# A change to a kernel

A Trainium2 kernel in raw Bass. Each change is traced through the code before it is run; then its result is given, and at the end why.

## The inputs

From the reference program:

~~~python
kernel_name = 'mk_macaron_d1_jaxref_r8_8bfac5'
~~~

The reference program's inputs, by name, type and shape:

~~~text
L0_attn_x: float32 [2, 1024, 128]
L0_attn_W_attn: float32 [128, 384]
L0_attn_b_attn: float32 [384]
L0_attn_W_proj: float32 [128, 128]
L0_attn_b_proj: float32 [128]
L0_attn_score_gain: float32 []
L0_ffn_gate_w: float32 [128, 8]
L0_ffn_gate_bias: float32 [8]
L0_ffn_w_gate: float32 [8, 128, 64]
L0_ffn_w_up: float32 [8, 128, 64]
L0_ffn_w_down: float32 [8, 64, 128]
L0_ffn_sw_gate: float32 [128, 128]
L0_ffn_sw_up: float32 [128, 128]
L0_ffn_sw_down: float32 [128, 128]
~~~

## The kernel

This version passes the check below. Parts that the changes do not touch are left out, as marked.

~~~python
from contextlib import ExitStack
import concourse.bass as bass
from concourse import mybir
F32 = mybir.dt.float32
BF16 = mybir.dt.bfloat16
ALU = mybir.AluOpType
ACT = mybir.ActivationFunctionType
P = 128
B, T, C = 2, 1024, 128
N_HEAD = 16
D = C // N_HEAD
N = B * T
NT = N // P
SPAN = 512
NSPAN = N // SPAN
TPS = SPAN // P
E, I = 8, 64
NCH = E * I // P
HCH = NCH + 1
EPS = 1e-5
PARTS = 3
G = 4
NQUAD = B * N_HEAD // G
QPB = NQUAD // B
NB = T // P
ROUNDS = [(0, None), (1, 7), (2, 6), (3, 5), (4, None)]
NR = len(ROUNDS)
STEPS = NR * G
HB = B * N_HEAD
QUARTERS = P // HB
QT = T // QUARTERS
HEAD_ROW = [N_HEAD, 0]
def width(block):
    return T - block * P
def tile_blocks(r):
    main, extra = ROUNDS[r]
    out = [(main, main * P, main * P)]
    if extra is not None:
        out.append((extra, 0, extra * P))
    return out
def tile_low(r):
    main, extra = ROUNDS[r]
    return 0 if extra is not None else main * P
def bank_pieces(lo, hi):
    return [(a, b) for a, b in ((lo, min(hi, SPAN)), (max(lo, SPAN), hi)) if a < b]
def upper_by_vector(r, g):
    return g % 2 == 1 and (r, g) != (2, 3)
def square_by_gpsimd(r, g):
    return not (g == G - 1 and r in (1, 3))
TILE_BANKS = [0, 1, 2, 4, 0, 5, 1, 2, 3, 5, 6, 0,
              2, 3, 4, 6, 0, 1, 3, 4, 5, 0, 1, 2,
              4, 5, 0, 2, 6, 3, 0, 5, 1, 6, 0, 3,
              2, 1, 5, 0, 4, 2, 5, 6, 0, 2, 3, 4,
              6, 0, 1, 2, 3, 4, 5, 6]
ACC_BANK = 7
HALF_ROWS = 16
def half_weights(w, half):
    return w[:, HALF_ROWS * (1 - half):HALF_ROWS * (1 - half) + 32]
def tile_units():
    banks = iter(TILE_BANKS)
    units = []
    for r in range(NR):
        for g in range(G):
            if r == NR - 1:
                units += [("lower", r, g, 1, next(banks)), ("upper", r, g, 1, next(banks))]
            else:
                units += [("lower", r, g, half, next(banks)) for half in (0, 1)]
                first = next(banks)
                units += [("upper", r, g, half, first + half) for half in (0, 1)]
    return units
class Chain:
    def __init__(self, engine, sem):
        self.engine, self.sem, self.n = engine, sem, 0
    def __call__(self, instruction):
        self.n += 1
        instruction.then_inc(self.sem, 1)
        self.engine.wait_ge(self.sem, self.n)
def build(nc, x_in, w_attn, b_attn, w_proj, b_proj, score_gain, gate_w, gate_bias,
          w_gate, w_up, w_down, sw_gate, sw_up, sw_down, out):
    ctx = ExitStack()
    with ctx:
        def sb(name, shape, dt=F32):
            return ctx.enter_context(nc.sbuf_tensor(name, shape, dt))
        def sem(name):
            return ctx.enter_context(nc.semaphore(name))
        m = type("Memory", (), {})()
        m.X = sb("X", [P, NT, C])
        m.xnT = sb("xnT", [P, N])
        m.WG = sb("WG", [P, HCH * P])
        m.WU = sb("WU", [P, HCH * P])
        m.WD = sb("WD", [P, HCH, C])
        m.WA = sb("WA", [P, 3 * C])
        m.WP = sb("WP", [P, C])
        m.gw = sb("gw", [P, 32])
        m.gb = sb("gb", [P, E])
        m.bqk = sb("bqk", [P, 2])
        m.bv = sb("bv", [P, C])
        m.bp = sb("bp", [P, C])
        m.gain = sb("gain", [P, 1])
        m.slope = sb("slope", [P, 2])
        m.ident = sb("ident", [P, P])
        m.identb = sb("identb", [P, P], BF16)
        m.sel = sb("sel", [P, NCH * P], BF16)
        m.ones_rows = sb("ones_rows", [P, 48])
        m.V = sb("V", [P, NQUAD, NB, G * D])
        m.upper = sb("upper", [P, NB, (B + 2) * N_HEAD])
        m.den = [sb(f"den{i}", [P, QT]) for i in range(B)]
        m.low = [sb(f"low{i}", [P, QT]) for i in range(B)]
        m.stats = sb("stats", [P, NT, 6])
        m.mv = sb("mv", [P, NT, 2])
        m.eps = sb("eps", [P, 1])
        m.table = sb("table", [P, 8])
        m.spread = sb("spread", [P, QUARTERS, B, N_HEAD * D])
        m.pick = sb("pick", [P, 2, 2, HB])
        m.Q = [sb(f"Q{i}", [P, G, T], BF16) for i in range(2)]
        m.K = [sb(f"K{i}", [P, G, T], BF16) for i in range(2)]
        m.masks = sb("masks", [P, NR - 1, T], BF16)
        m.Vq = sb("Vq", [P, NB, G, 48])
        m.arena = sb("arena", [P, 28 * 1024 + SPAN])
        m.bank = ctx.enter_context(nc.psum_tensor("bank", [P, 8 * SPAN], F32))
        m.psum = [m.bank[:, 2 * i * SPAN:2 * (i + 1) * SPAN] for i in range(4)]
        q_dram = nc.dram_tensor("q_parts", [B * N_HEAD, PARTS * D, T], BF16, kind="Internal").ap()
        k_dram = nc.dram_tensor("k_parts", [B * N_HEAD, PARTS * D, T], BF16, kind="Internal").ap()
        att_dram = nc.dram_tensor("att", [B * N_HEAD, 32, SPAN], F32, kind="Internal").ap()
        m.gate_loaded = sem("gate_loaded")
        m.shared_loaded, m.experts_loaded = sem("shared_weights_loaded"), sem("expert_weights_loaded")
        m.down_loaded, m.attention_loaded = sem("down_weights_loaded"), sem("attention_weights_loaded")
        m.operands_zeroed, m.attention_made = sem("operands_zeroed"), sem("attention_constants")
        m.parts_stored = sem("parts_stored")
        m.qk_loaded = [sem("qk_loaded0"), sem("qk_loaded1")]
        m.first_heads_loaded = sem("first_heads_loaded")
        start = Start(nc, m, sem, x_in, gate_w, gate_bias)
        f1_norm = layer_norm(nc, m, sem, "f1", Arena(m, NORM_AT), None, NSPAN)
        project = Project(nc, m, sem, layer_norm(nc, m, sem, "qkv", Arena(m, NORM_AT), None, NSPAN), q_dram, k_dram)
        weights = (w_attn, b_attn, w_proj, b_proj, score_gain, w_gate, w_up, w_down, sw_gate, sw_up, sw_down)
        first = First(nc, m, sem, start, f1_norm, project)
        layer(nc, m, sem, first, lambda sp: load_weights(m, sp, *weights), q_dram, k_dram, att_dram, out)
NORM_WORDS = NT * (C + 3)
NORM_AT = 10 * 1024
class Arena:
    def __init__(self, m, at=0):
        self.flat, self.at = m.arena, at
    def take(self, n, dt=F32):
        words = n if dt == F32 else n // 2
        view = self.flat[:, self.at:self.at + words]
        self.at += words
        assert self.at <= self.flat.shape[1], self.at
        return view if dt == F32 else view.bitcast(dt)
ATTENTION_DMAS = 7
def load_weights(m, sp, w_attn, b_attn, w_proj, b_proj, score_gain, w_gate, w_up, w_down, sw_gate, sw_up, sw_down):
    row = lambda v: v.rearrange("(a n) -> a n", a=1)
    by_h = lambda v: v.rearrange("h (e i) -> h e i", e=E)
    for dst, src in ((m.WG[:, E * I:], sw_gate), (m.WU[:, E * I:], sw_up)):
        sp.dma_start(dst, src).then_inc(m.shared_loaded, 16)
    for dst, src in ((by_h(m.WG[:, 0:E * I]), w_gate.rearrange("e h i -> h e i")),
                     (by_h(m.WU[:, 0:E * I]), w_up.rearrange("e h i -> h e i"))):
        sp.dma_start(dst, src).then_inc(m.experts_loaded, 16)
    for dst, src in ((m.WD[:, NCH, :], sw_down),
                     (m.WD[:, 0:NCH, :], w_down.rearrange("(c e) i h -> (e i) c h", e=E // NCH))):
        sp.dma_start(dst, src).then_inc(m.down_loaded, 16)
    for dst, src in ((m.WA[:, :], w_attn), (m.WP[:, :], w_proj),
                     (m.bqk[:, 0:1], b_attn[0:C].rearrange("(p a) -> p a", a=1)),
                     (m.bqk[:, 1:2], b_attn[C:2 * C].rearrange("(p a) -> p a", a=1)),
                     (m.bv[:, :], row(b_attn[2 * C:3 * C]).to_broadcast([P, C])),
                     (m.bp[:, :], row(b_proj).to_broadcast([P, C])),
                     (m.gain[:, :], score_gain.to_broadcast([P, 1]))):
        sp.dma_start(dst, src).then_inc(m.attention_loaded, 16)
    sp.wait_ge(m.attention_loaded, 16 * ATTENTION_DMAS)
class Start:
    def __init__(self, nc, m, sem, x_in, gate_w, gate_bias):
        self.nc, self.m = nc, m
        self.x_v = x_in.rearrange("b (n p) c -> p (b n) c", p=P)
        self.gate_w, self.gate_bias = gate_w, gate_bias
        self.x_loaded, self.made = [sem(f"x_loaded{i}") for i in range(NSPAN)], sem("constants_made")
        self.gw_zeroed, self.stats_ready = sem("gw_zeroed"), sem("x_stats")
    def sync(self, sp):
        for i in range(NSPAN):
            t = slice(i * TPS, (i + 1) * TPS)
            sp.dma_start(self.m.X[:, t, :], self.x_v[:, t, :]).then_inc(self.x_loaded[i], 16)
    def scalar(self, act):
        nc, m = self.nc, self.m
        act.wait_ge(self.gw_zeroed, 1)
        act.dma_start(m.gw[:, 0:E], self.gate_w).then_inc(m.gate_loaded, 16)
        act.dma_start(m.gb[:, :], self.gate_bias.rearrange("(a n) -> a n", a=1).to_broadcast([P, E]))\
            .then_inc(m.gate_loaded, 16)
        act.wait_ge(self.made, 1)
        nc.scalar.activation(m.table[:, 0:1], m.eps[:, :], ACT.Sqrt)
    def gpsimd(self, pool):
        nc, m, made = self.nc, self.m, self.made
        nc.gpsimd.memset(m.gw[:, :], 0.0).then_inc(self.gw_zeroed, 1)
        nc.gpsimd.memset(m.eps[:, :], EPS).then_inc(made, 1)
        nc.gpsimd.memset(m.ident[:, :], 0.0).then_inc(made, 1)
        nc.gpsimd.memset(m.identb[:, :], 0.0).then_inc(made, 1)
        nc.gpsimd.memset(m.sel[:, :], 0.0).then_inc(made, 1)
        link = Chain(pool, made)
        link.n = 4
        for t in (m.ident, m.identb):
            pool.wait_ge(made, 4)
            link(nc.gpsimd.affine_select(out=t[:, :], in_=t[:, :], compare_op=ALU.not_equal, fill=1.0,
                                         base=0, pattern=[[-1, P]], channel_multiplier=1))
        for part in range(PARTS):
            link(nc.gpsimd.affine_select(out=m.sel[:, :], in_=m.sel[:, :], compare_op=ALU.not_equal,
                                         fill=1.0, base=-E * part, pattern=[[-1, E], [0, I]],
                                         channel_multiplier=1))
    READY = 4 + 2 + PARTS
    def moments(self, dve, i, norm):
        dve.wait_ge(self.x_loaded[i], 16)
        span_stats(self.nc, self.m, i, self.stats_ready)
        span_moments(self.nc, self.m, dve, i, self.stats_ready).then_inc(norm.moments_ready, 1)
def attention_constants(nc, m, pool):
    zeroed, made = m.operands_zeroed, m.attention_made
    for t in (*m.Q, *m.K):
        nc.gpsimd.memset(t[64:P, :, :].rearrange("p g t -> p (g t)").bitcast(F32), 0.0).then_inc(zeroed, 1)
    pool.wait_ge(zeroed, 4)
    nc.gpsimd.memset(m.ones_rows[:, :], 0.0).then_inc(made, 1)
    nc.gpsimd.memset(m.spread[:, :, :, :], 0.0).then_inc(made, 1)
    nc.gpsimd.memset(m.Vq[:, :, :, :], 0.0).then_inc(made, 1)
    nc.gpsimd.memset(m.masks[:, :, :], 1.0).then_inc(made, 1)
    nc.gpsimd.memset(m.pick[:, :, :, :], 0.0)
    nc.gpsimd.memset(m.upper[:, :, :], 0.0)
    for b in range(B):
        nc.gpsimd.memset(m.den[b][:, :], 1.0)
        nc.gpsimd.memset(m.low[b][:, :], 0.0)
    link = Chain(pool, made)
    link.n = 4
    pool.wait_ge(made, 4)
    link(nc.gpsimd.memset(m.ones_rows[:, HALF_ROWS + D + 1:HALF_ROWS + D + 2], 1.0))
    link(nc.gpsimd.memset(m.Vq[:, :, :, HALF_ROWS + D:HALF_ROWS + D + 1], 1.0))
    for n in range(QUARTERS):
        last = nc.gpsimd.affine_select(out=m.spread[:, n], in_=m.spread[:, n], compare_op=ALU.not_equal,
                                       fill=1.0, base=-HB * n - HEAD_ROW[0],
                                       pattern=[[HEAD_ROW[0] - HEAD_ROW[1], B], [-1, N_HEAD], [0, D]],
                                       channel_multiplier=1)
    for half in range(2):
        nc.gpsimd.affine_select(out=m.pick[:, half], in_=m.pick[:, half], compare_op=ALU.not_equal, fill=1.0,
                                base=32 * (HEAD_ROW[B - 1] + N_HEAD - G) - HALF_ROWS * half - D,
                                pattern=[[-1, 2], [-32, HB]], channel_multiplier=1)
    for r in range(NR - 1):
        for blk, col, seq in tile_blocks(r):
            d = m.masks[:, r, col:col + P]
            last = nc.gpsimd.affine_select(out=d, in_=d, compare_op=ALU.is_ge, fill=0.0, base=0,
                                           pattern=[[1, P]], channel_multiplier=-1)
    link(last)
    for n in range(QUARTERS):
        link(nc.gpsimd.memset(m.den[B - 1][n * HB:n * HB + N_HEAD, :], 0.0))
ATTENTION_MADE = 4 + 2 + 1 + QUARTERS
def span_stats(nc, m, i, stats_ready):
    for k in range(TPS):
        t = bass.ds(i * TPS + k, 1)
        last = nc.vector.bn_stats(m.stats[:, t, :].rearrange("p a k -> p (a k)"),
                                  m.X[:, t, :].rearrange("p a c -> p (a c)"))
    last.then_inc(stats_ready, 1)
def span_moments(nc, m, dve, i, stats_ready):
    dve.wait_ge(stats_ready, i + 1)
    for t in range(i * TPS, (i + 1) * TPS):
        last = nc.vector.bn_aggr(m.mv[:, t, :], m.stats[:, t, :])
    return last
# ... lines 258 to 281 left out
def norm_root(nc, m, s, act, part=0):
    t = s.parts[part]
    nc.scalar.activation(s.std[:, t], m.mv[:, t, 1], ACT.Sqrt, bias=m.eps[:, 0:1]).then_inc(s.std_ready, 1)
def norm_last_tile(nc, m, s, act, i):
    t = (i + 1) * TPS - 1
    part = [t < p.stop for p in s.parts].index(True)
    act.wait_ge(s.rstd_ready, 2 * part + 2)
    nc.scalar.activation(s.xn[:, t, :], m.X[:, t, :], ACT.Identity, bias=s.shift[:, t:t + 1],
                         scale=s.rstd[:, t:t + 1]).then_inc(s.xn_ready_a, 1)
def norm_take(nc, m, s, act, i):
    act.wait_ge(s.xt_ready, i + 1)
    nc.scalar.activation(m.xnT[:, i * SPAN:(i + 1) * SPAN], s.banks[i % len(s.banks)], ACT.Copy)\
        .then_inc(s.xnT_ready, 1)
# ... lines 295 to 305 left out
def load_quad(nc, m, sp, q_dram, k_dram, q, buf, heads=None, done=None):
    heads, done = heads or range(G), done or m.qk_loaded[buf]
    some = slice(heads.start, heads.stop)
    rows = lambda v, lo, hi: v[bass.ds(q * G + heads.start, len(heads)), lo * D:hi * D, :].rearrange("h r t -> r h t")
    for turn in range(PARTS):
        at = turn * PARTS
        sp.dma_start(m.Q[buf][at * D:(at + PARTS) * D, some, :], rows(q_dram, 0, PARTS)).then_inc(done, 16)
        for lo, hi in ((turn, PARTS), (0, turn)):
            if lo < hi:
                sp.dma_start(m.K[buf][at * D:(at + hi - lo) * D, some, :], rows(k_dram, lo, hi)).then_inc(done, 16)
                at += hi - lo
LOAD_DMAS = 3 * PARTS - 1
FIRST_HEADS = 2
# ... lines 319 to 335 left out
    def rows(self, w, i, bank):
        n = "qk".index(w)
        return self.nc.tensor.matmul(bank, self.m.WA[:, n * C:(n + 1) * C], self.m.xnT[:, i * SPAN:(i + 1) * SPAN],
                                     start=True, stop=True)
    def values(self, i, bank):
        for k in range(TPS):
            t = i * TPS + k
            last = self.nc.tensor.matmul(bank[:, k * P:(k + 1) * P], self.m.xnT[:, t * P:(t + 1) * P],
                                         self.m.WA[:, 2 * C:], start=True, stop=True)
        return last
# ... lines 346 to 354 left out
    def take(self, act, i, bank):
        s = self.norm
        act.wait_ge(s.xt_ready, i + 1)
        self.nc.scalar.activation(self.m.xnT[:, i * SPAN:(i + 1) * SPAN], bank, ACT.Copy).then_inc(s.xnT_ready, 1)
    def q_full(self, i, bank):
        return self.nc.scalar.activation(self.full["q"][:, i * SPAN:(i + 1) * SPAN], bank, ACT.Identity,
                                         bias=self.qbias[:, 0:1], scale=self.sign[:, 0:1])
    def high_part(self, act, w, b):
        self.nc.scalar.activation(self.of(self.parts[w][0], b), self.of(self.full[w], b), ACT.Copy)\
            .then_inc(self.high[w], 1)
    def middle_part(self, act, w, b):
        act.wait_ge(self.rest_ready[w], b + 1)
        self.nc.scalar.activation(self.of(self.parts[w][1], b), self.of(self.rest[w], b), ACT.Copy)\
            .then_inc(self.middle[w], 1)
    def rest_part(self, engine, op, w, b):
        engine.wait_ge(self.high[w], b + 1)
        op(self.of(self.rest[w], b), self.of(self.full[w], b), self.of(self.parts[w][0], b), ALU.subtract)\
            .then_inc(self.rest_ready[w], 1)
    def low_part(self, engine, op, w, b):
        engine.wait_ge(self.middle[w], b + 1)
        op(self.of(self.parts[w][2], b), self.of(self.rest[w], b), self.of(self.parts[w][1], b), ALU.subtract)\
            .then_inc(self.low[w], 1)
    def signs(self, dve, link):
        nc, m = self.nc, self.m
        dve.wait_ge(m.attention_loaded, 16 * ATTENTION_DMAS)
        link(nc.vector.tensor_scalar(self.sign, m.gain[:, :], 0.0, None, ALU.is_gt))
        link(nc.vector.tensor_scalar(self.neg, m.gain[:, :], 0.0, None, ALU.is_lt))
        link(nc.vector.tensor_tensor(self.sign, self.sign, self.neg, ALU.subtract))
        nc.vector.tensor_tensor(self.qbias, m.bqk[:, 0:1], self.sign, ALU.mult).then_inc(self.sign_ready, 1)
    def k_full(self, i, bank):
        return self.nc.vector.tensor_scalar(self.full["k"][:, i * SPAN:(i + 1) * SPAN], bank, self.m.bqk[:, 1:2], 0.0,
                                            ALU.add, ALU.add, accum_out=self.ksum[:, i:i + 1])
    def centre_k(self, link, b):
        nc, spb = self.nc, NSPAN // B
        mean, k = self.kmean[:, b:b + 1], self.of(self.full["k"], b)
        link(nc.vector.tensor_tensor(mean, self.ksum[:, spb * b:spb * b + 1], self.ksum[:, spb * b + 1:spb * b + 2],
                                     ALU.add))
        link(nc.vector.tensor_scalar(mean, mean, -1.0 / T, None, ALU.mult))
        nc.vector.tensor_scalar(k, k, mean, None, ALU.add).then_inc(self.k_centred, 1)
    def v_full(self, op, i, src):
        b, n0 = i // (NSPAN // B), i * TPS % NB
        qn = lambda v: v.rearrange("p n (q c) -> p q n c", q=QPB)
        return op(self.m.V[:, b * QPB:(b + 1) * QPB, n0:n0 + TPS, :], qn(src.rearrange("p (n c) -> p n c", n=TPS)),
                  qn(self.m.bv[:, :].unsqueeze(1).to_broadcast([P, TPS, C])), ALU.add)
    def store(self, sp, b):
        for n, ready in enumerate((self.high, self.middle, self.low)):
            for w in "qk":
                sp.wait_ge(ready[w], b + 1)
                rows = self.dram[w][b * N_HEAD:(b + 1) * N_HEAD, n * D:(n + 1) * D, :]
                sp.dma_start(rows, self.of(self.parts[w][n], b)).then_inc(self.m.parts_stored, 16)
    def store_and_load(self, sp):
        self.store(sp, 0)
        sp.wait_ge(self.m.parts_stored, 16 * 2 * PARTS)
        sp.wait_ge(self.m.operands_zeroed, 4)
        q, k = self.dram["q"], self.dram["k"]
        load_quad(self.nc, self.m, sp, q, k, 0, 0, range(FIRST_HEADS), self.m.first_heads_loaded)
        load_quad(self.nc, self.m, sp, q, k, 0, 0, range(FIRST_HEADS, G))
class First:
    LEAD, HELD = 5, 6
    ORDER = [NCH, 0, 1, 2, 3]
    LAST = NSPAN * HCH
    PER_B = NSPAN // B
# ... lines 417 to 456 left out
    def new_items(self, n):
        if n == 0 or n == 5 or n == 10:
            return range(0)
        if n < 15:
            r = self.LEAD + n - 1 - n // HCH
            return range(r, r + 1)
        r = 17 if n == 15 else n + 3
        return range(r, r + 2 if n == 15 else r + 1)
    def tensor(self, pe):
# ... lines 466 to 482 left out
        def turn_scores(half):
            pe.wait_ge(self.exT_ready, half + 1)
            rows = slice(64 * half, 64 * (half + 1))
            for k in range(TPS):
                last = nc.tensor.transpose(self.ex_ps[half][:, k * P + 64 * half:k * P + 64 * (half + 1)],
                                           self.exT[rows, k * P:(k + 1) * P], m.ident[rows, rows])
            last.then_inc(self.ex_ready, 1)
# ... lines 490 to 537 left out
        def item(r):
            gate_half(r)
            up_half(r)
# ... lines 541 to 586 left out
        for n in range(self.LAST):
# ... lines 588 to 602 left out
            if n == 19:
                pe.wait_ge(project.norm.xnT_ready, 2)
                project.transpose(pe, 2, self.attention_xt_ps[2])
            if n and not self.routed(n):
                turn_back(self.span_of(n) - 1)
            down(n)
# ... lines 609 to 615 left out
    def scalar(self, act):
        nc, m, s, project = self.nc, self.m, self.norm, self.project
        def take(i):
            act.wait_ge(s.xt_ready, i + 1)
            nc.scalar.activation(m.xnT[:, i * SPAN:(i + 1) * SPAN], self.xt_ps[i], ACT.Copy).then_inc(s.xnT_ready, 1)
        def sigmoid(half):
            act.wait_ge(self.logits_ready, half + 1)
            rows = slice(64 * half, 64 * (half + 1))
            nc.scalar.activation(self.exT[rows, :], self.logit_ps[half][rows, :], ACT.Sigmoid)\
                .then_inc(self.exT_ready, 1)
        def take_weights(half):
            for j in range(self.PER_B * half, self.PER_B * (half + 1)):
                act.wait_ge(self.wt_ready, j + 1)
                nc.scalar.activation(self.wT[0:PARTS * E, j * SPAN:(j + 1) * SPAN],
                                     self.wt_ps[half][32 * j:32 * j + PARTS * E, 0:SPAN], ACT.Copy)\
                    .then_inc(self.wT_ready, 1)
        def take_out(i):
            act.wait_ge(self.down_read, HCH * (i + 1))
            if i:
                act.wait_ge(self.yt_ready, i)
            nc.scalar.activation(self.yT, self.down_ps, ACT.Copy, scale=0.5).then_inc(self.y_ready, 1)
# ... lines 637 to 651 left out
        def root(norm, i):
            act.wait_ge(norm.moments_ready, i + 1)
            norm_root(nc, m, norm, act, i)
# ... lines 655 to 674 left out
        for n in range(self.LAST):
            if n and not self.routed(n):
                take_out(self.span_of(n) - 1)
            for r in self.new_items(n):
# ... lines 679 to 741 left out
    def vector(self, dve, finish):
# ... lines 743 to 753 left out
        def better(v, won, n, distances):
            for d in distances:
                nc.vector.tensor_tensor(won[:, :, d:n, d - 1], v[:, :, 0:n - d], v[:, :, d:n], ALU.is_ge)
                last = nc.vector.tensor_tensor(won[:, :, 0:d, d - 1], v[:, :, n - d:n], v[:, :, 0:d], ALU.is_gt)
            return last
# ... lines 759 to 767 left out
        def better_experts(t, distances):
            link(better(self.kept[:, t], self.won[:, t], E, distances))
        def pick_experts(t):
            link(nc.vector.tensor_reduce(self.rank[:, t], self.won[:, t], mybir.AxisListType.X, ALU.add))
            link(nc.vector.scalar_tensor_tensor(self.weight[:, t], self.rank[:, t], 2.0, self.score[:, t],
                                                ALU.is_lt, ALU.mult))
# ... lines 774 to 799 left out
        def scale(n):
            dve.wait_ge(self.prod_ready, self.nth_item[n] + 1)
            dve.wait_ge(self.weights_spread, self.nth_routed(n) + 1)
            h = self.hid[:, n % self.HELD, :]
            nc.vector.tensor_tensor(h, h, self.weights_ps, ALU.mult).then_inc(self.scaled, 1)
        def add_to_x(i):
            dve.wait_ge(self.yt_ready, i + 1)
            xs = m.X[:, i * TPS:(i + 1) * TPS, :].rearrange("p n c -> p (n c)")
            nc.vector.tensor_tensor(xs, self.back_ps, xs, ALU.add).then_inc(self.x_added, 1)
        def moments(i):
            dve.wait_ge(self.x_added, i + 1)
            span_stats(nc, m, i, self.stats_ready)
            span_moments(nc, m, dve, i, self.stats_ready).then_inc(project.norm.moments_ready, 1)
        now, later = slice(0, NT // B), slice(NT // B, NT)
        self.start.moments(dve, 0, s)
        norm_vector(nc, m, s, dve, 0)
        self.start.moments(dve, 1, s)
        norm_vector(nc, m, s, dve, 1)
        self.start.moments(dve, 2, s)
        self.start.moments(dve, 3, s)
        dve.wait_ge(m.gate_loaded, 16 * 2)
        norm_vector(nc, m, s, dve, 2)
        norm_vector(nc, m, s, dve, 3)
        scores(0)
        pick_groups(now)
        item(0)
        better_experts(now, range(1, E))
        pick_experts(now)
        item(1)
        weigh(now)
        item(2)
        item(3)
        item(4)
        for n in range(self.LAST):
            if self.routed(n):
                scale(n)
            for r in self.new_items(n):
                item(r)
            if n % HCH == 1 and n > 1:
                add_to_x(self.span_of(n) - 1)
                moments(self.span_of(n) - 1)
            if n == 1:
                scores(1)
                pick_groups(later)
            if n == 2:
                better_experts(later, range(1, E // 2))
            if n == 3:
                better_experts(later, range(E // 2, E))
                pick_experts(later)
            if n == 4:
                weigh(later)
            if n == 9:
                project.signs(dve, link)
                finish.slope(dve)
            if n in (12, 13):
                norm_vector(nc, m, project.norm, dve, n - 12)
            if n == 15:
                dve.wait_ge(self.prod_ready, 19)
                project.centre_k(link, 0)
            if n == 17:
                norm_vector(nc, m, project.norm, dve, 2)
                project.rest_part(dve, nc.vector.tensor_tensor, "k", 0)
        add_to_x(NSPAN - 1)
        moments(NSPAN - 1)
        item(23)
        norm_vector(nc, m, project.norm, dve, 3)
        item(24)
        item(25)
        dve.wait_ge(self.prod_ready, 26)
        project.centre_k(link, 1)
def layer(nc, m, sem, first, load, q_dram, k_dram, att_dram, out):
    start, project = first.start, first.project
    a = Arena(m)
    Q, K, masks, Vq = m.Q, m.K, m.masks, m.Vq
    wide_tile = lambda: a.take(G * T).rearrange("p (g t) -> p g t", g=G)
    half_tile = lambda: a.take(G * SPAN).rearrange("p (g t) -> p g t", g=G)
    relus, powers = [wide_tile() for _ in range(2)], [wide_tile() for _ in range(NR - 1)] + [half_tile()]
    relus = [relus[0], relus[1], relus[0], relus[1], half_tile()]
    Y = lambda r, g: relus[r][:, g, :]
    Z = lambda r, g: powers[r][:, g, :]
    off = lambda r: SPAN if r == NR - 1 else 0
    sums = a.take(SPAN)
    acc = m.bank[:, ACC_BANK * SPAN:(ACC_BANK + 1) * SPAN]
    lower_ready, upper_ready = sem("lower_ready"), sem("upper_ready")
    relu_done, square_done = sem("relu_done"), sem("square_done")
    upper_v, upper_a = sem("upper_summed_vector"), sem("upper_summed_scalar")
    fourth_p, fourth_a = sem("fourth_gpsimd"), sem("fourth_scalar")
    sums_out, sums_stored = sem("sums_out"), sem("sums_stored")
    power_summed, relu_summed = sem("power_round_summed"), sem("relu_round_summed")
    sums_free = sem("sums_free")
    vq_ready = sem("vq_ready")
    finish = Finish(nc, m, sem, out)
    steps = [(r, g) for r in range(NR) for g in range(G)]
    count = lambda who, upto, inclusive=True: sum(who(r, g) for r, g in steps[:steps.index(upto) + inclusive])
    all_of = lambda who: sum(who(r, g) for r, g in steps)
    by_v, by_a = upper_by_vector, lambda r, g: not upper_by_vector(r, g)
    sq_p, sq_a = square_by_gpsimd, lambda r, g: not square_by_gpsimd(r, g)
    NV, NA, NP4, NA4 = all_of(by_v), all_of(by_a), all_of(sq_p), all_of(sq_a)
    units = tile_units()
    bank_of = {unit[:4]: unit[4] for unit in units}
    halves = lambda r: (1,) if r == NR - 1 else (0, 1)
    NRELU = sum(len(halves(r)) for r, g in steps)
    relus_upto = lambda r, g, half: sum(len(halves(rr)) for rr, gg in steps[:steps.index((r, g))]) + 1 + halves(r).index(half)
    def upper_at(r, g, col):
        half = halves(r)[0]
        return bank_of["upper", r, g, half] * SPAN + col - half * SPAN
    def quads(engine, body):
        body(0, 0, 1)
        with engine.Fori(0, NQUAD // 2 - 1) as pair:
            body(2 * pair + 1, 1, pair + 1)
            body(2 * pair + 2, 0, pair + 2)
        body(NQUAD - 1, 1, NQUAD // 2)
    first_quad = lambda q: isinstance(q, int) and q == 0
    last_quad = lambda q: isinstance(q, int) and q == NQUAD - 1
    with nc.Block() as block:
        @block.sync
        def _(sp):
            def store(n):
                sp.wait_ge(sums_out, n)
                for g in range(G):
                    head = att_dram[bass.ds((n - 1) * G + g, 1)].rearrange("h k t -> (h k) t")
                    sp.dma_start(head, sums[32 * g:32 * (g + 1), :]).then_inc(sums_stored, 16)
                sp.wait_ge(sums_stored, 16 * G * n)
                sp.sem_inc(sums_free, 1)
            def body(q, buf, nth):
                if not last_quad(q):
                    if not first_quad(q):
                        sp.wait_ge(upper_ready, q * STEPS)
                    load_quad(nc, m, sp, q_dram, k_dram, q + 1, 1 - buf)
                if not first_quad(q):
                    store(q)
            start.sync(sp)
            load(sp)
            project.store_and_load(sp)
            sp.sem_inc(sums_free, 1)
            sp.wait_ge(m.qk_loaded[0], 16 * LOAD_DMAS)
            project.store(sp, 1)
            sp.wait_ge(m.parts_stored, 16 * 4 * PARTS)
            quads(sp, body)
            finish.load(sp, att_dram)
            sp.wait_ge(sums_out, NQUAD)
            finish.load_last_quad(sp, sums)
            finish.store(sp)
        @block.tensor
        def _(pe):
            def wait_bank(q, kind, r, g, half):
                bank = bank_of[kind, r, g, half]
                n = units.index((kind, r, g, half, bank))
                back = next(k for k in range(1, 2 * len(units)) if units[n - k][4] == bank)
                if n < back and first_quad(q):
                    return
                k, rr, gg, hh, _ = units[n - back]
                qq = q - 1 if n < back else q
                if k == "lower":
                    pe.wait_ge(relu_done, qq * NRELU + relus_upto(rr, gg, hh))
                elif by_v(rr, gg):
                    pe.wait_ge(upper_v, qq * NV + count(by_v, (rr, gg)))
                else:
                    pe.wait_ge(upper_a, qq * NA + count(by_a, (rr, gg)))
            def fill(q, par, r, g, kind):
                left, right = (K, Q) if kind == "lower" else (Q, K)
                for half in halves(r):
                    wait_bank(q, kind, r, g, half)
                    at = bank_of[kind, r, g, half] * SPAN - half * SPAN
                    for blk, col, seq in tile_blocks(r):
                        for lo, hi in bank_pieces(col, col + width(blk)):
                            if lo // SPAN == half:
                                s0 = seq + lo - col
                                for j in range(0, P, 32):
                                    last = nc.tensor.matmul(m.bank[j:j + 32, at + lo:at + hi],
                                                            left[par][:, g, blk * P + j:blk * P + j + 32],
                                                            right[par][:, g, s0:s0 + hi - lo], start=True, stop=True)
                    if kind == "lower":
                        last.then_inc(lower_ready, 1)
                if kind == "upper":
                    last.then_inc(upper_ready, 1)
            def pieces(q, what, r):
                skip = P if what == "relu" else 0
                cut = [(blk, lo, hi, seq - col) for blk, col, seq in tile_blocks(r)
                       for lo, hi in bank_pieces(col + skip, col + width(blk))]
                return [(q, what, r, n == 0, n == len(cut) - 1, *c) for n, c in enumerate(cut)]
            def add_piece(q, what, r, first, last, blk, lo, hi, to_seq):
                if first and what == "relu":
                    pe.wait_ge(relu_done, q * NRELU + relus_upto(r, G - 1, 1))
                    if r == 0 and not first_quad(q):
                        pe.wait_ge(sums_out, q)
                if first and what == "power":
                    pe.wait_ge(fourth_p, q * NP4 + count(sq_p, (r, G - 1)))
                    pe.wait_ge(fourth_a, q * NA4 + count(sq_a, (r, G - 1)))
                    if r == 0:
                        pe.wait_ge(vq_ready, q + 1)
                s0 = lo + to_seq
                half = s0 // SPAN
                at = s0 - half * SPAN
                start = first and what == "relu" and r == 0
                stop = last and what == "power" and r == NR - 1
                for g in range(G):
                    src = (Z if what == "power" else Y)(r, g)[:, lo - off(r):hi - off(r)]
                    w = half_weights(Vq[:, blk, g, :] if what == "power" else m.ones_rows[:, :], half)
                    mm = nc.tensor.matmul(acc[32 * g:32 * (g + 1), at:at + hi - lo], w, src, start=start,
                                          stop=stop, skip_group_check=True)
                if last:
                    mm.then_inc(relu_summed if what == "relu" else power_summed, 1)
            def plan(q, r):
                last = [] if first_quad(q) else [q - 1]
                some = lambda quad, what, rr: [x for p in quad for x in pieces(p, what, rr)]
                if r == 1:
                    return [[], some(last, "power", 4), [], some([q], "relu", 0)]
                work = {0: some(last, "relu", 3) + some(last, "power", 3) + some(last, "relu", 4),
                        2: some([q], "power", 0) + some([q], "relu", 1),
                        3: some([q], "power", 1) + some([q], "relu", 2),
                        4: some([q], "power", 2)}[r]
                return [work[g * len(work) // G:(g + 1) * len(work) // G] for g in range(G)]
            def body(q, buf, nth):
                if first_quad(q):
                    pe.wait_ge(m.first_heads_loaded, 16 * LOAD_DMAS)
                else:
                    pe.wait_ge(m.qk_loaded[buf], nth * (16 * LOAD_DMAS))
                for r, g in steps:
                    if first_quad(q) and (r, g) == (0, FIRST_HEADS):
                        pe.wait_ge(m.qk_loaded[buf], 16 * LOAD_DMAS)
                    for kind in ("lower", "upper"):
                        if first_quad(q) and (r, g, kind) == (0, 0, "upper"):
                            pe.wait_ge(first.prod_ready, len(first.items))
                        fill(q, buf, r, g, kind)
                    for piece in plan(q, r)[g]:
                        add_piece(*piece)
            first.tensor(pe)
            pe.wait_ge(m.attention_made, ATTENTION_MADE)
            pe.wait_ge(first.x_added, NSPAN)
            pe.wait_ge(first.silu_ready, len(first.items))
            for q in range(NQUAD):
                body(q, q % 2, q // 2 + 1)
            pe.wait_ge(upper_a, (NQUAD - 1) * NA + count(by_a, (NR - 1, 0)))
            finish.turn_upper(pe, 0)
            pe.wait_ge(relu_done, NQUAD * NRELU)
            pe.wait_ge(upper_v, NQUAD * NV)
            pe.wait_ge(upper_a, NQUAD * NA)
            finish.turn_upper(pe, 1)
            for what, r in (("relu", 3), ("power", 3), ("relu", 4), ("power", 4)):
                if (what, r) == ("power", 4):
                    finish.spread_inverse(pe, 0)
                    finish.spread_inverse(pe, 1)
                    finish.project(pe, 0)
                    finish.project(pe, 1)
                for piece in pieces(NQUAD - 1, what, r):
                    add_piece(*piece)
            finish.pick_last_quad(pe, sums, sums_out)
            finish.tensor(pe)
        @block.vector
        def _(dve):
            def body(q, buf, nth):
                for r, g in steps:
                    before = {0: -3, 1: -2, 2: 0, 3: 1, 4: -1}[r]
                    if r in (2, 3) or not first_quad(q):
                        dve.wait_ge(relu_summed, q * NR + before + 1)
                        dve.wait_ge(square_done, (q * NR + before) * G + g + 1)
                    if first_quad(q) and (r, g) == (NR - 1, 0):
                        dve.wait_ge(m.parts_stored, 16 * 4 * PARTS)
                    for half in halves(r):
                        dve.wait_ge(lower_ready, q * NRELU + relus_upto(r, g, half))
                        at = bank_of["lower", r, g, half] * SPAN
                        y0 = half * SPAN - off(r)
                        mask = masks[:, 0, 0:SPAN] if r == NR - 1 else masks[:, r, half * SPAN:(half + 1) * SPAN]
                        nc.vector.scalar_tensor_tensor(Y(r, g)[:, y0:y0 + SPAN], m.bank[:, at:at + SPAN], 0.0, mask,
                                                       ALU.max, ALU.mult).then_inc(relu_done, 1)
                    if by_v(r, g):
                        dve.wait_ge(upper_ready, q * STEPS + r * G + g + 1)
                        for blk, col, seq in tile_blocks(r):
                            src = m.bank[:, upper_at(r, g, col):upper_at(r, g, col) + width(blk)]
                            last = nc.vector.tensor_scalar(src, src, 0.0, 0.0, ALU.max, ALU.add,
                                                           accum_out=m.upper[:, blk, bass.ds(q * G + g + N_HEAD, 1)])
                        last.then_inc(upper_v, 1)
            first.vector(dve, finish)
            dve.wait_ge(m.attention_made, ATTENTION_MADE)
            quads(dve, body)
            finish.vector(dve)
        @block.scalar
        def _(act):
            def evacuate(n):
                act.wait_ge(power_summed, n * NR)
                act.wait_ge(sums_free, n)
                nc.scalar.activation(sums, acc, ACT.Copy).then_inc(sums_out, 1)
            def body(q, buf, nth):
                for r, g in steps:
                    if (r, g) == (1, 2) and not first_quad(q):
                        evacuate(q)
                    n = q * STEPS + r * G + g + 1
                    if by_a(r, g):
                        act.wait_ge(upper_ready, n)
                        for blk, col, seq in tile_blocks(r):
                            src = m.bank[:, upper_at(r, g, col):upper_at(r, g, col) + width(blk)]
                            last = nc.scalar.activation(src, src, ACT.Relu,
                                                        accum_out=m.upper[:, blk, bass.ds(q * G + g + N_HEAD, 1)])
                        last.then_inc(upper_a, 1)
                    z = Z(r, g)[:, tile_low(r) - off(r):T - off(r)]
                    if not first_quad(q):
                        act.wait_ge(power_summed, (q - 1) * NR + r + 1)
                    elif (r, g) == (1, 0):
                        act.wait_ge(project.rest_ready["q"], B)
                        act.wait_ge(project.rest_ready["k"], B)
                    elif (r, g) == (2, 0):
                        act.wait_ge(project.low["q"], B)
                        act.wait_ge(project.low["k"], B)
                    elif (r, g) == (NR - 2, 0):
                        act.wait_ge(project.v_out, B)
                        act.wait_ge(m.parts_stored, 16 * 4 * PARTS)
                    act.wait_ge(relu_done, q * NRELU + relus_upto(r, g, 1))
                    nc.scalar.activation(z, Y(r, g)[:, tile_low(r) - off(r):T - off(r)], ACT.Square)\
                        .then_inc(square_done, 1)
                    if sq_a(r, g):
                        act.wait_ge(square_done, n)
                        nc.scalar.activation(z, z, ACT.Square).then_inc(fourth_a, 1)
            first.scalar(act)
            act.wait_ge(m.attention_made, ATTENTION_MADE)
            quads(act, body)
            finish.fourth(act)
            evacuate(NQUAD)
            finish.scalar(act)
        @block.gpsimd
        def _(pool):
            def copy_v(q):
                src = m.V[:, bass.ds(q, 1), :, :].rearrange("p q n (g d) -> p (q n) g d", g=G)
                nc.gpsimd.tensor_copy(Vq[:, :, :, HALF_ROWS:HALF_ROWS + D], src).then_inc(vq_ready, 1)
            def body(q, buf, nth):
                for r, g in steps:
                    if (r, g) == (1, 0) and not first_quad(q):
                        pool.wait_ge(power_summed, q * NR)
                        copy_v(q)
                    if sq_p(r, g):
                        pool.wait_ge(square_done, q * STEPS + r * G + g + 1)
                        lo = tile_low(r) - off(r)
                        hi = T - off(r)
                        z = Z(r, g)[:, lo:hi]
                        nc.gpsimd.tensor_tensor(z, z, z, ALU.mult).then_inc(fourth_p, 1)
            first.gpsimd(pool)
            pool.wait_ge(first.prod_ready, len(first.items))
            copy_v(0)
            quads(pool, body)
            finish.gpsimd(pool, power_summed)
class Finish:
    LEAD, HELD = 5, 6
    ORDER = [NCH, 0, 1, 2, 3]
    LAST = NSPAN * HCH
    FREE_AT = 2 * G * T
    AHEAD_FROM = 12
    PER_B = NSPAN // B
    def __init__(self, nc, m, sem, out):
        self.nc, self.m, self.out = nc, m, out
        self.num = m.xnT
        self.num_loaded = [sem("num_loaded0"), sem("num_loaded1")]
        self.sums_loaded = [sem("merge_sums_loaded0"), sem("merge_sums_loaded1")]
        self.num_dmas = [2, 2 + 2 * G]
        self.upper_t, self.rden_ready, self.spread_ready = sem("upper_t"), sem("rden_ready"), sem("rden_spread")
        self.relus_whole, self.squared, self.fourth_whole = sem("relus_whole"), sem("relus_squared"), sem("relus_fourth")
        self.chain, self.att_ready, self.proj_ready = sem("merge_chain"), sem("att_ready"), sem("proj_ready")
        self.attention_added, self.stats_ready = sem("attention_added"), sem("attention_stats")
        self.xn_ready_p = sem("f2_xn_ready_gpsimd")
        self.picked, self.bias_added = sem("last_quad_picked"), sem("projection_bias_added")
        a = Arena(m, self.FREE_AT)
        self.norm = layer_norm(nc, m, sem, "f2", a, None)
        self.norm.parts = [slice(0, TPS), slice(TPS, 2 * TPS), slice(2 * TPS, NT)]
        tile8 = lambda k=E: a.take(NT * k).rearrange("p (n e) -> p n e", n=NT)
        self.score, self.kept, self.rank, self.weight, self.rest = (tile8() for _ in range(5))
        self.gsum, self.grank = (tile8(E // 2) for _ in range(2))
        self.won = a.take(NT * E * (E - 1)).rearrange("p (n e d) -> p n e d", n=NT, e=E)
        self.gwon = a.take(NT * (E // 2) * (E // 2 - 1)).rearrange("p (n e d) -> p n e d", n=NT, e=E // 2)
        self.exT = a.take(SPAN)
        self.wsum, self.winv = a.take(NT), a.take(NT)
        self.parts = a.take(NT * PARTS * E, BF16).rearrange("p (n k e) -> p n k e", n=NT, k=PARTS)
        self.wT = a.take(N, BF16)
        self.silu = a.take(2 * SPAN).rearrange("p (k n) -> p k n", k=2)
        self.hid = a.take(self.HELD * SPAN).rearrange("p (k n) -> p k n", k=self.HELD)
        self.yT = a.take(SPAN)
        assert a.at <= 5 * G * T
        self.scored = sem("f2_scored")
        self.logits_ready, self.exT_ready, self.ex_ready = sem("f2_logits"), sem("f2_exT"), sem("f2_ex")
        self.parts_ready, self.wt_ready = sem("f2_parts_ready"), sem("f2_wt_ready")
        self.wT_zeroed, self.wT_ready = sem("f2_wT_zeroed"), sem("f2_wT_ready")
        self.gate_ready, self.up_ready, self.weights_spread = sem("f2_gate"), sem("f2_up"), sem("f2_spread")
        self.silu_ready, self.prod_ready, self.scaled = sem("f2_silu"), sem("f2_prod"), sem("f2_scaled")
        self.down_read, self.y_ready = sem("f2_down"), sem("f2_y")
        self.yt_ready, self.x_added, self.stored = sem("f2_yt"), sem("f2_x"), sem("f2_stored")
        banks = [m.bank[:, k * SPAN:(k + 1) * SPAN] for k in range(8)]
        self.side, self.back_ps = banks[6], banks[7]
        self.back_banks = [self.back_ps, banks[0]]
        self.gate_ps, self.up_ps = banks[0:2], banks[2:4]
        self.weights_ps, self.down_ps = banks[4], banks[5]
        self.upper_ps = [banks[0][:, 0:QT], self.side[:, 0:QT]]
        self.den_ps = self.side[:, QT:]
        self.spread_ps = [banks[2], banks[3], self.side, banks[5]]
        self.proj_ps = [banks[1], banks[4], self.side, self.back_ps]
        self.xt_ps = [banks[2], banks[3], self.side, self.back_ps]
        self.logit_ps = [banks[5], self.side]
        self.ex_ps = [self.back_ps, self.side]
        self.wt_ps = [self.back_ps.bitcast(BF16), self.side.bitcast(BF16)]
    span_of = staticmethod(lambda n: n // HCH)
    chunk_of = staticmethod(lambda n: Finish.ORDER[n % HCH])
    routed = staticmethod(lambda n: n % HCH > 0)
    nth_routed = staticmethod(lambda n: n // HCH * NCH + n % HCH - 1)
    half_of = staticmethod(lambda i: i // Finish.PER_B)
    def pieces_of(self, i):
        return [slice(0, SPAN)] if i < NSPAN - 1 else [slice(0, SPAN // 2), slice(SPAN // 2, SPAN)]
    def weights_bank(self, n):
        return self.side if n > self.AHEAD_FROM and self.nth_routed(n) % 2 else self.weights_ps
    def new_items(self, n):
        upto = lambda k: min(self.LAST, self.LEAD + k - k // HCH)
        return range(upto(n - 1), upto(n)) if n else range(0)
    def load(self, sp, att_dram):
        m = self.m
        for b in range(B):
            heads = N_HEAD if b < B - 1 else N_HEAD - G
            v = att_dram[b * N_HEAD:b * N_HEAD + heads].rearrange("h (f k) t -> h f k t", f=2)
# ... lines 1213 to 1255 left out
    def project(self, pe, i):
        pe.wait_ge(self.att_ready, i + 1)
        for k in range(TPS):
            t = i * TPS + k
            last = self.nc.tensor.matmul(self.proj_ps[i][:, k * P:(k + 1) * P], self.num[:, t * P:(t + 1) * P],
                                         self.m.WP[:, :], start=True, stop=True)
        last.then_inc(self.proj_ready, 1)
# ... lines 1263 to 1270 left out
    def tensor(self, pe):
# ... lines 1272 to 1322 left out
        def item(r):
            gate_half(r)
            up_half(r)
# ... lines 1326 to 1367 left out
        for n in range(self.LAST):
            if self.routed(n) and n != 11 and n <= self.AHEAD_FROM:
                spread_weights(n)
            for r in self.new_items(n):
# ... lines 1372 to 1384 left out
            if n == 6:
                turn_scores(1)
            if self.AHEAD_FROM <= n < self.LAST - 1 and self.routed(n + 1):
                spread_weights(n + 1)
            if n and not self.routed(n):
                turn_back(self.span_of(n) - 1)
            down(n)
# ... lines 1392 to 1394 left out
    def fourth(self, act):
        nc, mad = self.nc, self.m.low[0][:, :]
        act.wait_ge(self.relus_whole, 1)
        nc.scalar.activation(mad, mad, ACT.Square, scale=self.m.slope[:, 1:2]).then_inc(self.squared, 1)
        act.wait_ge(self.squared, 1)
        nc.scalar.activation(mad, mad, ACT.Square).then_inc(self.fourth_whole, 1)
    def scalar(self, act):
        nc, m, s = self.nc, self.m, self.norm
        def take(i):
            act.wait_ge(s.xt_ready, i + 1)
            nc.scalar.activation(m.xnT[:, i * SPAN:(i + 1) * SPAN], self.xt_ps[i], ACT.Copy).then_inc(s.xnT_ready, 1)
        def sigmoid(half):
            act.wait_ge(self.logits_ready, half + 1)
            rows = slice(64 * half, 64 * (half + 1))
            nc.scalar.activation(self.exT[rows, :], self.logit_ps[half][rows, :], ACT.Sigmoid)\
                .then_inc(self.exT_ready, 1)
        def take_weights(half):
            for j in range(self.PER_B * half, self.PER_B * (half + 1)):
                act.wait_ge(self.wt_ready, j + 1)
                nc.scalar.activation(self.wT[0:PARTS * E, j * SPAN:(j + 1) * SPAN],
                                     self.wt_ps[half][32 * j:32 * j + PARTS * E, 0:SPAN], ACT.Copy)\
                    .then_inc(self.wT_ready, 1)
# ... lines 1417 to 1423 left out
        def item(r):
            act.wait_ge(self.gate_ready, r + 1)
            if r >= 2:
                act.wait_ge(self.prod_ready, r - 1)
            nc.scalar.activation(self.silu[:, r % 2, :], self.gate_ps[r % 2], ACT.Silu).then_inc(self.silu_ready, 1)
        def root(half):
            act.wait_ge(s.moments_ready, half + 1)
            norm_root(nc, m, s, act, half)
        def norm_tiles(i):
            act.wait_ge(s.rstd_ready, 2 * len(s.parts))
            for t in range(i * TPS, (i + 1) * TPS):
                nc.scalar.activation(s.xn[:, t, :], m.X[:, t, :], ACT.Identity, bias=s.shift[:, t:t + 1],
                                     scale=s.rstd[:, t:t + 1]).then_inc(s.xn_ready_a, 1)
# ... lines 1437 to 1450 left out
        for n in range(self.LAST):
            if n and not self.routed(n):
                take_out(self.span_of(n) - 1)
            for r in self.new_items(n):
# ... lines 1455 to 1481 left out
    def slope(self, dve):
        nc, m = self.nc, self.m
        self.link = Chain(dve, self.chain)
        whole, square = m.slope[:, 1:2], m.slope[:, 0:1]
        self.link(nc.vector.reciprocal(whole, m.gain[:, :]))
        self.link(nc.vector.tensor_scalar(whole, whole, 2.0 / T, None, ALU.mult))
        self.link(nc.vector.tensor_tensor(square, whole, whole, ALU.mult))
    def vector(self, dve):
# ... lines 1490 to 1516 left out
        def add_attention(i):
            dve.wait_ge(self.bias_added, self.half_of(i) + 1)
            dve.wait_ge(self.proj_ready, i + 1)
            xs = m.X[:, i * TPS:(i + 1) * TPS, :].rearrange("p n c -> p (n c)")
            nc.vector.tensor_tensor(xs, self.proj_ps[i], xs, ALU.add).then_inc(self.attention_added, 1)
        def moments(i):
            dve.wait_ge(self.attention_added, i + 1)
            span_stats(nc, m, i, self.stats_ready)
            last = span_moments(nc, m, dve, i, self.stats_ready)
            if i != self.PER_B:
                last.then_inc(s.moments_ready, 1)
# ... lines 1528 to 1542 left out
        def better(v, won, n, distances):
            for d in distances:
                nc.vector.tensor_tensor(won[:, :, d:n, d - 1], v[:, :, 0:n - d], v[:, :, d:n], ALU.is_ge)
                last = nc.vector.tensor_tensor(won[:, :, 0:d, d - 1], v[:, :, n - d:n], v[:, :, 0:d], ALU.is_gt)
            return last
# ... lines 1548 to 1556 left out
        def better_experts(t, distances):
            link(better(self.kept[:, t], self.won[:, t], E, distances))
        def pick_experts(t):
            link(nc.vector.tensor_reduce(self.rank[:, t], self.won[:, t], mybir.AxisListType.X, ALU.add))
            link(nc.vector.scalar_tensor_tensor(self.weight[:, t], self.rank[:, t], 2.0, self.score[:, t],
                                                ALU.is_lt, ALU.mult))
# ... lines 1563 to 1581 left out
        def scale(n):
            dve.wait_ge(self.prod_ready, n + 1)
            dve.wait_ge(self.weights_spread, self.nth_routed(n) + 1)
            h = self.hid[:, n % self.HELD, :]
            nc.vector.tensor_tensor(h, h, self.weights_bank(n), ALU.mult).then_inc(self.scaled, 1)
        def add_to_x(i):
            for n, part in enumerate(self.pieces_of(i)):
                dve.wait_ge(self.yt_ready, i + n + 1)
                xs = m.X[:, i * TPS + part.start // P:i * TPS + part.stop // P, :].rearrange("p n c -> p (n c)")
                nc.vector.tensor_tensor(xs, self.back_banks[n][:, part], xs, ALU.add).then_inc(self.x_added, 1)
# ... lines 1592 to 1614 left out
        for n in range(self.LAST):
            if self.routed(n):
                scale(n)
            for r in self.new_items(n):
                item(r)
            if n % HCH == 1 and n > 1:
                add_to_x(self.span_of(n) - 1)
            if n in (0, 1):
# ... lines 1623 to 1637 left out
_INS = ['L0_attn_x', 'L0_attn_W_attn', 'L0_attn_b_attn', 'L0_attn_W_proj', 'L0_attn_b_proj', 'L0_attn_score_gain',
        'L0_ffn_gate_w', 'L0_ffn_gate_bias', 'L0_ffn_w_gate', 'L0_ffn_w_up', 'L0_ffn_w_down', 'L0_ffn_sw_gate',
        'L0_ffn_sw_up', 'L0_ffn_sw_down']
def kernel(**inputs):
# ... lines 1642 to 1646 left out
    for name in _INS:
# ... lines 1648 to 1651 left out
        args.append(nc.dram_tensor(f"in_{name}", a.shape, mybir.dt.from_np(a.dtype), kind="ExternalInput").ap())
    out = nc.dram_tensor("out_x", (B, T, C), F32, kind="ExternalOutput").ap()
# ... lines 1654 to 1657 left out
~~~

## The check

Each version is built for the chip and then run in the instruction-level simulator with its race detector on. The run must end, and the outputs must be finite and agree with the reference within bounds. A version can fail by a data race, a semaphore race, a deadlock, NaN or inf, wrong values, a read of memory that it has not written, or a refusal by the build. The simulator fills memory that was never written with NaN and refuses most reads of bytes that still belong to an earlier tile.

## Change 1, to the kernel above

~~~diff
--- before.py
+++ after.py
@@ -46,7 +46,7 @@
 def upper_by_vector(r, g):
     return g % 2 == 1 and (r, g) != (2, 3)
 def square_by_gpsimd(r, g):
-    return not (g == G - 1 and r in (1, 3))
+    return not (g == G - 1 and r in (1, 4))
 TILE_BANKS = [0, 1, 2, 4, 0, 5, 1, 2, 3, 5, 6, 0,
               2, 3, 4, 6, 0, 1, 3, 4, 5, 0, 1, 2,
               4, 5, 0, 2, 6, 3, 0, 5, 1, 6, 0, 3,
@@ -1009,6 +1009,10 @@
                         2: some([q], "power", 0) + some([q], "relu", 1),
                         3: some([q], "power", 1) + some([q], "relu", 2),
                         4: some([q], "power", 2)}[r]
+                if r == 2:
+                    return [work[0:1], work[1:2], work[2:3], []]
+                if r == 3:
+                    return [[], some([q], "relu", 1)[1:] + work[0:1], work[1:3], work[3:]]
                 return [work[g * len(work) // G:(g + 1) * len(work) // G] for g in range(G)]
             def body(q, buf, nth):
                 if first_quad(q):
~~~

### Trace

1. The diff, hunk by hunk.
- `square_by_gpsimd`: the steps whose fourth power ScalarE takes change from (1,3),(3,3) to (1,3),(4,3). This touches Z(3,3), Z(4,3), `fourth_p`, `fourth_a` and their counts.
- `plan`: explicit per-head lists for r == 2 and r == 3. This touches the order of accumulating matmuls into bank 7 relative to the fills, and the step at which `relu_summed` and `power_summed` rise.

2. Do the fourth-power counts still agree? There are 20 steps with two exceptions, so NP4 = 18 and NA4 = 2, as before. For r = 3 the "power" wait becomes count(sq_p,(3,3)) = 15 and count(sq_a,(3,3)) = 1; for r = 4 it is 18 and 2. Both producers use the same predicate. At (4,3) ScalarE runs `act.wait_ge(square_done, n)` before squaring `z` in place, and GpSimd skips that step. The per-quad counts are consistent; the body of `finish.gpsimd` is left out.

3. Are all pieces still issued exactly once?
- power 0: block 0, columns 0–512 and 512–1024, two pieces.
- relu 1: block 1 after the skip, 256–512 and 512–1024; block 7 after the skip is empty. Two pieces.
- power 1: 128–512, 512–1024, and block 7 at 0–128. Three pieces.
- relu 2: 384–512, 512–1024, and block 6 at 128–256. Three pieces.

Round 2's `work` has 4 entries; the new lists issue entries 0, 1, 2 and leave entry 3 (the last relu 1 piece). Round 3 issues nothing at g = 0; at g = 1 it issues `some([q], "relu", 1)[1:]`, which is that piece, plus `work[0:1]`; then work[1:3], and work[3:]. Nothing is lost or doubled, and the order among pieces is unchanged. Bank 7 gets the same sums in the same order.

4. When does `relu_summed` rise now? `if last: mm.then_inc(relu_summed ...)` sits on the last relu 1 piece. Formerly it was at step (2,3); now it is at step (3,1). In quad 0, relu 0 gives value 1 at (1,3), and relu 1 gives value 2 only at (3,1). In quad q the values are 5q+1 and 5q+2.

5. Who waits for that value? VectorE's body: `before = {0: -3, 1: -2, 2: 0, 3: 1, 4: -1}[r]`, then `dve.wait_ge(relu_summed, q * NR + before + 1)` for r in (2, 3), even in the first quad. At (3,0) this is 2 in quad 0. The wait guards `relus[1]`, which round 3 reuses from round 1. VectorE therefore makes no relu of (3,0) until PE has finished its relu 1 pieces at (3,1).

6. Can PE reach those pieces without the relus of (3,0)? In `body` both `fill` calls of a step come before `for piece in plan(q, r)[g]`. Round 3's bank entries are 2,1,5 for g = 0 and 0,4,2 for g = 1. The units are:
- (3,0): lower in banks 2 and 1, upper in 5 and 6.
- (3,1): lower in banks 0 and 4, upper in 2 and 3.

For ("upper",3,1,0), bank 2, the search for `back` steps over banks 4, 0, 6, 5, 1 and ends at back = 6, the unit ("lower",3,0,0). `wait_bank` then executes `pe.wait_ge(relu_done, qq * NRELU + relus_upto(rr, gg, hh))`. Twelve earlier steps of two halves give 24, so the wait is for 25 in quad 0.

7. What is `relu_done` at that moment? VectorE has completed rounds 0 to 2, which is 24. The 25th increment belongs to the `scalar_tensor_tensor` of (3,0) half 0, behind the VectorE wait for `relu_summed` ≥ 2. PE holds `relu_summed` at 1, and its next increment lies behind the wait for `relu_done` ≥ 25 in the same PE program. Each engine's wait blocks its later instructions, and no other engine increments either semaphore. The cycle is closed.

8. Could another schedule avoid it? Both waits are unconditional: `n < back` is false for this unit, and r = 3 passes the VectorE condition in quad 0. In the earlier plan the increment came at (2,3), ahead of every (3,·) fill, so moving the piece past the (3,1) upper fill creates the cycle. `relu_done` can also not rise through `first`, because `layer` creates it after `first` is built and does not pass it to `first`.

9. Weighing: the fourth-power swap holds its counts, and the piece order keeps the sums. The deferred relu 1 piece makes PE and VectorE wait on each other in quad 0 at step (3,1), on every schedule, before any output. A deadlock is the forecast.

Verdict before the run: it deadlocks (chance of passing: 3 in 100).

### Result

The version deadlocked.

~~~text
DeadlockException: Deadlock detected!
simulate(): machine quiescent with 60 timeline(s) still parked — deadlock:
  core 0 I-1042: parked on SemWait { wait: SyncWait { sync_type: semaphore, id: 165, ant_name: Some("relu_done"), wait_mode: sem_ge_imm, wait_value: Some(25), wait_reg: None }, receive_overhead_ns: 29 }
  core 0 I-5992: parked on SemWait { wait: SyncWait { sync_type: semaphore, id: 174, ant_name: Some("relu_round_summed"), wait_mode: sem_ge_imm, wait_value: Some(2), wait_reg: None }, rec
~~~

## Trying a fix

Steps 5 to 7 found this fault: VectorE is parked on `relu_round_summed` (`relu_summed`) at 2 and PE on `relu_done` at 25. The message is cut inside its second entry. The last relu 1 piece must precede the (3,1) fills; slot (3,0) suffices and keeps it out of round 2.

~~~diff
--- before.py
+++ after.py
@@ -1013,5 +1013,5 @@
                     return [work[0:1], work[1:2], work[2:3], []]
                 if r == 3:
-                    return [[], some([q], "relu", 1)[1:] + work[0:1], work[1:3], work[3:]]
+                    return [some([q], "relu", 1)[1:], work[0:1], work[1:3], work[3:]]
                 return [work[g * len(work) // G:(g + 1) * len(work) // G] for g in range(G)]
             def body(q, buf, nth):
~~~

The (3,0) fills reuse banks 2, 1, 5 and 6, last used by units of (2,2) and (2,3), so they need no relu of round 3. PE then issues the piece, `relu_summed` reaches 2, and VectorE makes relus 25 and 26. Piece order and counts are unchanged. The remaining risk is the swapped fourth power meeting left-out code in `finish.gpsimd`; the printed counts use one predicate, which makes that risk small. Chance of passing: 91 in 100.

The patched version passed the check.

The run confirms that slot (3,0) opens the cycle and that the `square_by_gpsimd` swap passes with it; it was not run on a chip, and neither hunk was tested alone. The patch cures the fault. It gives up round 3's empty first slot; (2,3) would serve too. "must precede the (3,1) fills" is too wide: the lower fill reuses banks 0 and 4, last used in (2,3), so only the upper fill waits on (3,0).

## Why change 1 failed

The rule comes from the code: an increment that another engine needs before it can free a bank must be issued ahead of the fill that waits for that bank. Before the change round 2's even split of `work` put the last relu 1 piece at (2,3), ahead of every round 3 fill. A chip would hang too (not run): the Trainium skill's page on debugging hangs names an unsatisfiable set of semaphore waits as a usual cause.

The trace in hindsight. The forecast was right, and by the real cause. Steps 5 to 7 decided it. Recounted: 12 steps of two halves give 24, `back` is 6, NP4 is 18 and NA4 is 2, and the pieces number 2, 2, 3 and 3.

Step 2 left `finish.gpsimd` open as unprinted; the patched version keeps the fourth-power swap, so the simulator raises nothing against it there. Step 3's claim that no piece is lost or doubled also stands: the fault lay in when the piece is issued, not in how many there are.

To carry over. When a matmul that carries a semaphore increment is moved later in one engine's program, list the waits that then come before it, and follow each to see whether its producer waits for that same increment.
